# A change to a kernel

A Trainium2 kernel in raw Bass. Each change is traced through the code before it is run; then its result is given, and at the end why.

## The inputs

From the reference program:

~~~python
kernel_name = 'mk_xattn_seq_d1_seqx_r2_03d48e'
~~~

The reference program's inputs, by name, type and shape:

~~~text
x: float32 [4, 1024, 1024]
ctx_2048: float32 [4, 1601, 1024]
mask_Bx1xSxS2_ff0: float32 [4, 1, 1024, 1601]
L0_xattn_Wq: float32 [1024, 1024]
L0_xattn_bq: float32 [1024]
L0_xattn_Wk: float32 [1024, 256]
L0_xattn_bk: float32 [256]
L0_xattn_Wv: float32 [1024, 256]
L0_xattn_bv: float32 [256]
L0_xattn_Wo: float32 [1024, 1024]
L0_xattn_bo: float32 [1024]
L0_xattn_gamma: float32 [1024]
L0_xattn_beta: float32 [1024]
~~~

## The kernel

This version passes the check below. Parts that the changes do not touch are left out, as marked.

~~~python
from contextlib import ExitStack
import numpy as np
import concourse.bass as bass
from concourse import mybir
F32 = mybir.dt.float32
F32R = mybir.dt.float32r
ALU = mybir.AluOpType
ACT = mybir.ActivationFunctionType
P = 128
B, L, H = 4, 1024, 1024
S = 1601
NH, KVH, HD = 32, 8, 32
G = NH // KVH
KV = KVH * HD
KT = H // P
SCALE = float(HD) ** -0.5
# ... lines 17 to 26 stand in the diff
ST = -(-S // P)
SLAST = S - (ST - 1) * P
STACK = 3 * HD
SHIFT = STACK + 3
OQ = 256
MT = B * L // P
FMAX = 3.0e38
FAR = 1.0e37
SPAD = 1604
HALVES = ((0, 400, 400), (800, 1202, 402))
def xattn_program(nc, x, ctx_kv, mask, wq, bq, wk, bk, wv, bv, wo, bo, gamma, beta, out):
    x_flat = x.rearrange("b l h -> (b l) h")
    ctx_flat = ctx_kv.rearrange("b s h -> (b s) h")
# ... lines 40 to 46 stand in the diff
    r_dram = nc.dram_tensor("reciprocals", [NSTEP, G, LQ], F32, kind="Internal").ap()
    with ExitStack() as whole:
        ident = whole.enter_context(nc.sbuf_tensor("ident", [P, P], F32))
        mask_sum = whole.enter_context(nc.sbuf_tensor("mask_sum", [P, MT], F32))
        project(nc, x_flat, ctx_flat, mask_flat, wq, bq, wk, bk, wv, bv, q_dram, k_dram, v_dram, ident, mask_sum)
# ... lines 52 to 57 stand in the diff
        def sem(name):
            return held.enter_context(nc.semaphore(name))
# ... lines 60 to 114 stand in the diff
        full = [sb(f"full{i}", [P, XC]) for i in range(2)]
# ... lines 116 to 125 stand in the diff
        sum_done = sem("sum_done")
        sum_read = sem("sum_read")
        part_hi = sem("part_hi")
# ... lines 129 to 339 stand in the diff
    NROW = G * LQ // P
    LEAD = 6
    LAG = 2
    POOL = (0, 1, 3, 4, 6, 7, 9, 10)
    REST = tuple(st for st in range(ST) if st not in POOL)
    RINGS = (4, 2)
    SUMS_AT = 2
    PACE = [(1, 1, 0, 1) if st == SUMS_AT or (st - LAG) % ST in REST else (1, 0, 1, 0) for st in range(ST)]
    assert sum(map(sum, PACE)) == 2 * NROW
    MIXED_AT, DENOM_AT = 2, 3
    TURN_AT = 10
    NPOOL = len(POOL) - 1
    QB = 4
    NLT = LQ // P
    NB = L // LQ
    def ring(st):
        return (POOL, RINGS[0], 0) if st in POOL else (REST, RINGS[1], RINGS[0])
    def buffer(s, st):
        tiles, size, first = ring(st)
        return first + (s * len(tiles) + tiles.index(st)) % size
    def tile_before(s, st):
        tiles, size, _ = ring(st)
        n = s * len(tiles) + tiles.index(st) - size
        return n // len(tiles), tiles[n % len(tiles)]
    with ExitStack() as held:
        def sb(name, shape, dt=F32):
            return held.enter_context(nc.sbuf_tensor(name, shape, dt))
        def sem(name):
            return held.enter_context(nc.semaphore(name))
        q_sb = [sb(f"q_sb{i}", [SHIFT, G, LQ], F32R) for i in range(QB)]
        k_sb = [sb(f"k_sb{i}", [SHIFT, SPAD], F32R) for i in range(QB)]
        v_sb = [sb(f"v_sb{i}", [P, ST, HD]) for i in range(QB)]
        mask_max = sb("mask_max", [P, NLT, SPAD])
        mask_exp = sb("mask_exp", [P, NLT, S])
# ... lines 374 to 377 left out
        parts = sb("parts", [P, 3, NROW], F32R)
# ... lines 379 to 386 left out
        score = [held.enter_context(nc.psum_tensor(f"score{i}", [P, 2, 512], F32)) for i in range(2)]
        logit = [held.enter_context(nc.psum_tensor(f"logit{i}", [P, LQ], F32)) for i in range(2)]
        mixed = held.enter_context(nc.psum_tensor("mixed", [P, LQ], F32))
# ... lines 390 to 394 left out
        mask_in = [sem(f"mask_in{i}") for i in range(NLT)]
# ... lines 396 to 406 left out
        turn_done = sem("turn_done2")
# ... lines 408 to 410 left out
        exp_done = sem("exp_done")
# ... lines 412 to 417 left out
        mixed_stored = [sem(f"mixed_stored{i}") for i in range(2)]
        denom_stored = [sem(f"denom_stored{i}") for i in range(2)]
        LOGITS0, MIX0, MAX0 = QB * ST * G, QB * ST, 2 * NROW
        block = held.enter_context(nc.Block())
        @block.sync
        def _(sp):
            sp.wait_ge(flag_done, 1)
            any_mask = sp.value_load(flag[0:1, 0:1], min_val=0, max_val=1)
            def load_step(b, lq, n):
                a, j = b * NB + lq, n % QB
                step = a * KVH + n
                sp.wait_ge(logit_done, step * (ST * G) + ST * G)
                sp.sem_inc(sync_seen, 1)
                for r, part in enumerate((0, 1, 0)):
# ... lines 432 to 438 stand in the diff
                cols = slice(n * HD, (n + 1) * HD)
                sp.dma_start(v_sb[j][:, 0:ST - 1, :], v_dram[bass.ds(b * S, (ST - 1) * P), cols].rearrange("(t p) d -> p t d", p=P)).then_inc(v_in[j], 16)
                sp.dma_start(v_sb[j][0:SLAST, ST - 1, :], v_dram[bass.ds(b * S + (ST - 1) * P, SLAST), cols]).then_inc(v_in[j], 16)
            def load_mask(a, lt):
                sp.wait_ge(max_done, a * (2 * NROW * KVH) + 2 * G * (lt + 1))
                sp.sem_inc(sync_seen, 1)
                sp.dma_start(mask_max[:, lt, 0:S], mask_flat[bass.ds(a * LQ + lt * P, P), :]).then_inc(mask_in[lt], 16)
            def mask_landed(a, lt):
                sp.wait_ge(mask_in[lt], a * 16 + 16)
                sp.sem_inc(mask_ready[lt], KVH // QUAD)
            def load_mask_exp(a):
                with sp.If(any_mask > 0):
                    sp.wait_ge(logit_done, a * (KVH * ST * G) + LOGITS0)
                    sp.sem_inc(sync_seen, 1)
                    for lt in range(NLT):
                        sp.dma_start(mask_exp[:, lt, :], mask_flat[bass.ds(a * LQ + lt * P, P), :]).then_inc(mask_exp_in, 16)
            def shift(step, j):
                sp.wait_ge(turn_copied, step + 1)
                sp.sem_inc(sync_seen, 1)
# ... lines 458 to 460 left out
            def store(step, par):
                sp.wait_ge(mixed_copied, step + 1)
                sp.sem_inc(sync_seen, 1)
                sp.dma_start(a_dram[bass.ds(step, 1)].rearrange("a p l -> (a p) l"), mixed_sb[par][:]).then_inc(mixed_stored[par], 16)
                sp.wait_ge(denom_copied, step + 1)
                sp.sem_inc(sync_seen, 1)
                sp.dma_start(d_dram[bass.ds(step, 1)].rearrange("a h l -> (a h) l"), denom_sb[par][0:P:HD, :]).then_inc(denom_stored[par], 16)
            def batch(b, first=False, last=False):
                for lq in range(NB):
                    for n in range(KVH):
                        a = b * NB + lq
                        step = a * KVH + n
# ... lines 473 to 481 left out
                        final = last and lq == NB - 1
# ... lines 483 to 510 left out
        def _(pool):
# ... lines 512 to 519 left out
            def add(quad, s, n):
                step, st = quad * QUAD + s, POOL[n + 1]
                pool.wait_ge(exp_done, quad * (QUAD * ST * G) + (s * ST + st + 1) * G)
                if n == 0:
                    pool.wait_ge(denom_done, step + 1)
                    first = weights[buffer(s, POOL[0])]
                else:
                    pool.wait_ge(pool_added, step * NPOOL + n)
                    first = sum_pool[s % 2]
                nc.gpsimd.tensor_tensor(sum_pool[s % 2][:], first[:], weights[buffer(s, st)][:], ALU.add).then_inc(pool_added, 1)
            pool.wait_ge(flag_done, 1)
            any_mask = pool.value_load(flag[0:1, 0:1], min_val=0, max_val=1)
            with pool.Fori(0, NLQ) as a:
                with pool.If(any_mask > 0):
                    pool.wait_ge(mask_exp_in, a * (16 * NLT) + 16 * NLT)
                    pool.sem_inc(mask_exp_seen, 1)
                    nc.gpsimd.tensor_scalar(mask_exp[:], mask_exp[:], -FAR, None, ALU.max).then_inc(mask_exp_ready, KVH // QUAD)
                for q in range(KVH // QUAD):
                    for s in range(QUAD):
                        for n in range(NPOOL):
                            add(a * (KVH // QUAD) + q, s, n)
        @block.tensor
        def _(pe):
            pe.sem_inc(logit_done, LOGITS0)
            pe.sem_inc(mix_done, MIX0)
            pe.sem_inc(denom_done, 2)
            pe.wait_ge(const_done, 2 + 2 * QB)
            pe.wait_ge(count_done, 1)
            nc.tensor.matmul(denom[0:1, 0:1], count[:], ones[:, 0:1], start=True, stop=True).then_inc(total_done, 1)
            def scores(quad, m, j):
                buf, k = m // NROW % QB, m % NROW
                lt, h = k // G, k % G
                if k == 0 and j == 0:
                    pe.wait_ge(qk_in[buf], quad * 96 + 96 * (m // (NROW * QUAD) + 1))
                if not (isinstance(quad, int) and quad * QUAD * NROW + m == 0):
                    pe.wait_ge(max_done, quad * (2 * QUAD * NROW) + (2 * m + j - 1 + MAX0))
                s0, s1, w = HALVES[j]
                for c, start in enumerate((s0, s1)):
                    last = nc.tensor.matmul(score[j][:, c, 0:w], q_sb[buf][0:STACK, h, lt * P:(lt + 1) * P], k_sb[buf][0:STACK, start:start + w], start=True, stop=True)
                last.then_inc(score_done, 1)
            def turn(quad, s):
# ... lines 561 to 567 stand in the diff
                n = (s * ST + st) * G + h
                if st == 0 and h == 0:
                    pe.wait_ge(shift_in[s], quad * 48 + 48)
                    if masked:
                        pe.wait_ge(mask_exp_ready, quad + 1)
                if not (isinstance(quad, int) and quad == 0 and n < 2):
                    pe.wait_ge(exp_done, quad * (QUAD * ST * G) + (n - 1))
                if st == TURN_AT + 1 and h == 0:
                    step = quad * QUAD + s
                    pe.wait_ge(turn_copied, NSTEP if isinstance(step, int) and step == NSTEP - 1 else step + 2)
                w = min(P, S - st * P)
                keys = slice(st * P, st * P + w)
                bank = logit[h % 2]
                if masked:
                    for lt in range(NLT):
                        nc.tensor.matmul(bank[0:w, lt * P:(lt + 1) * P], mask_exp[:, lt, keys], ident[:], start=(lt == 0), stop=False, skip_group_check=True)
                nc.tensor.matmul(bank[0:w, :], k_sb[s][:, keys], q_sb[s][:, h, :], start=not masked, stop=True, skip_group_check=masked).then_inc(logit_done, 1)
            def sum_heads(out, lhs, rhs, w, start, stop, a=0, b=LQ):
                for h in range(G):
                    last = nc.tensor.matmul(out[h * HD:(h + 1) * HD, a:b], lhs, rhs[0:w, h, a:b], start=start, stop=stop, skip_group_check=b - a < LQ)
                return last
            def mix(quad, tile, a=0, b=LQ):
                s, st = tile // ST % QUAD, tile % ST
                if a == 0:
                    if st == 0:
                        pe.wait_ge(v_in[s], quad * 32 + 32)
                        if not (isinstance(quad, int) and quad * QUAD + s == 0):
                            pe.wait_ge(mixed_copied, quad * QUAD + s)
                    pe.wait_ge(exp_done, quad * (QUAD * ST * G) + (tile + 1) * G)
                w = min(P, S - st * P)
                last = sum_heads(mixed, v_sb[s][0:w, st, :], weights[buffer(s, st)], w, st == 0 and a == 0, st == ST - 1, a, b)
                if b == LQ:
                    last.then_inc(mix_done, 1)
            def total(quad, tile):
                s, st = tile // ST % QUAD, tile % ST
                if st == REST[0] and not (isinstance(quad, int) and quad * QUAD + s == 0):
                    pe.wait_ge(denom_copied, quad * QUAD + s)
                pe.wait_ge(exp_done, quad * (QUAD * ST * G) + (tile + 1) * G)
                w = min(P, S - st * P)
                sum_heads(denom, ones[0:w, :], weights[buffer(s, st)], w, st == REST[0], False)
            def denominators(step, par):
                pe.wait_ge(pool_added, step * NPOOL + NPOOL)
                sum_heads(denom, ones[:], sum_pool[par], P, False, True).then_inc(denom_done, 1)
# ... lines 611 to 656 left out
        def _(dve):
# ... lines 658 to 662 left out
            def maxima(quad, m, j):
# ... lines 664 to 672 left out
                s0, _, w = HALVES[j]
                half, whole = half_max[:, m % 2:m % 2 + 1], row_max[m // NROW % 2][:, h, lt:lt + 1]
# ... lines 675 to 708 left out
        def _(act):
# ... lines 710 to 712 left out
            def exponents(quad, s, st, h):
                n = (s * ST + st) * G + h
                before, old = tile_before(s, st)
# ... lines 716 to 754 left out
def output(nc, x_flat, wo, bo, gamma, beta, a_dram, d_dram, r_dram, out_flat):
    NT = OQ // P
    NOB = B * L // OQ
    with ExitStack() as held:
        def sb(name, shape, dt=F32):
            return held.enter_context(nc.sbuf_tensor(name, shape, dt))
        def sem(name):
            return held.enter_context(nc.semaphore(name))
# ... lines 763 to 776 left out
        acc = [held.enter_context(nc.psum_tensor(f"acc{i}", [P, 2, 512], F32)) for i in range(NT)]
        w_in, rows_in = sem("wo_in"), sem("rows_const_in")
        w_hi_done, w_lo_done = sem("wo_hi_done"), sem("wo_lo_done")
# ... lines 780 to 793 left out
        final = sem("final")
        stored = sem("out_stored")
        free = [sem(f"total_free{i}") for i in range(NT)]
        block = held.enter_context(nc.Block())
        @block.sync
        def _(sp):
            sp.dma_start(dens[:], d_dram.rearrange("a h l -> (a h l)").rearrange("(p n) -> p n", p=P)).then_inc(dens_in, 16)
            sp.dma_start(wo_raw[:], wo.rearrange("(t p) n -> p t n", p=P)).then_inc(w_in, 16)
            for row, src in ((bo_row, bo), (gamma_row, gamma), (beta_row, beta)):
                sp.dma_start(row[:], src.partition_broadcast(P)).then_inc(rows_in, 16)
            sp.wait_ge(dens_recip, 1)
            sp.dma_start(r_dram.rearrange("a h l -> (a h l)").rearrange("(p n) -> p n", p=P), dens[:]).then_inc(dens_out, 16)
            sp.wait_ge(dens_out, 16)
            def load_block(i, j):
                sp.wait_ge(a_lo_done, i * 2 + (j + 1))
                cols = slice(j * OQ, (j + 1) * OQ)
                sp.dma_start(a_in[j][:], a_dram[bass.ds(i * KVH, KVH), :, cols].rearrange("k p l -> p k l")).then_inc(a_landed[j], 16)
                for h in range(G):
                    sp.dma_start(r_in[j][h * HD:(h + 1) * HD], r_dram[bass.ds(i * KVH, KVH), h, cols].partition_broadcast(HD)).then_inc(a_landed[j], 16)
            def load_x(i, j):
                for t in range(NT):
                    sp.wait_ge(total_done, i * (2 * NT) + (j * NT + t + 1))
                    sp.dma_start(resid[t][:], x_flat[bass.ds(i * (2 * OQ) + (j * OQ + t * P), P), :]).then_inc(x_landed[t], 16)
            for j in range(2):
                load_block(0, j)
            with sp.Fori(0, NOB // 2 - 1) as i:
                for j in range(2):
                    load_x(i, j)
                    load_block(i + 1, j)
            for j in range(2):
                load_x(NOB // 2 - 1, j)
        @block.tensor
        def _(pe):
            pe.sem_inc(proj_done, 2 * NT)
            pe.wait_ge(w_lo_done, KVH)
            with pe.Fori(0, NOB // 2) as i:
                for j in range(2):
                    pe.wait_ge(a_lo_done, i * 2 + (j + 3))
                    for t in range(NT):
                        pe.wait_ge(total_done, i * (2 * NT) + (j * NT + t + 1))
                        cols = slice(t * P, (t + 1) * P)
                        for n in range(2):
                            out_cols = slice(n * 512, (n + 1) * 512)
                            terms = [(a, w, k) for a, w in ((a_hi[j], wo_hi), (a_lo[j], wo_hi), (a_hi[j], wo_lo)) for k in range(KVH)]
                            for m, (a, w, k) in enumerate(terms):
                                last = nc.tensor.matmul(acc[t][:, n, :], a[:, k, cols], w[:, k, out_cols], start=(m == 0), stop=(m == len(terms) - 1))
                        last.then_inc(proj_done, 1)
        @block.scalar
        def _(act):
            act.wait_ge(w_in, 16)
            for k in range(KVH):
                nc.scalar.copy(wo_hi[:, k, :], wo_raw[:, k, :]).then_inc(w_hi_done, 1)
            act.wait_ge(eps_done, 1)
            def split_hi(pair, j):
                act.wait_ge(normed_done, pair * 2 + (j + 1))
                act.wait_ge(proj_done, (pair * 2 + j) * NT + NT)
                nc.scalar.copy(a_hi[j][:], a_in[j][:]).then_inc(a_hi_done, 1)
            def deviations(pair, j):
                for t in range(NT):
                    act.wait_ge(chain, ((pair * 2 + j) * NT + (t + 1)) * 3)
                    nc.scalar.activation(spread[t][:, 0:1], moments[t][:, 1:2], ACT.Sqrt, bias=eps[:]).then_inc(std_done, 1)
            split_hi(0, 0)
            with act.Fori(0, NOB // 2 - 1) as i:
                split_hi(i, 1)
                deviations(i, 0)
                split_hi(i + 1, 0)
                deviations(i, 1)
            split_hi(NOB // 2 - 1, 1)
            deviations(NOB // 2 - 1, 0)
            deviations(NOB // 2 - 1, 1)
# ... lines 864 to 875 left out
            def split_lo(i, j):
                dve.wait_ge(a_hi_done, i * 2 + (j + 1))
                nc.vector.tensor_tensor(a_lo[j][:], a_in[j][:], a_hi[j][:].bitcast(F32), ALU.subtract).then_inc(a_lo_done, 1)
# ... lines 879 to 911 left out
        def _(pool):
            nc.gpsimd.memset(eps[:], EPS).then_inc(eps_done, 1)
            for t in range(NT):
                pool.sem_inc(free[t], 1)
            pool.wait_ge(rows_in, 48)
            def add_bias(i, j, t):
                pool.wait_ge(x_landed[t], i * 32 + (j * 16 + 16))
                nc.gpsimd.tensor_tensor(resid[t][:], resid[t][:], bo_row[:], ALU.add).then_inc(resid_done, 1)
            with pool.Fori(0, NOB // 2) as i:
                for j in range(2):
                    for t in range(NT):
                        add_bias(i, j, t)
                    for t in range(NT):
                        n = i * (2 * NT) + (j * NT + t)
                        pool.wait_ge(scaled, n * 2 + 2)
                        nc.gpsimd.tensor_tensor(total[t][:], total[t][:], beta_row[:], ALU.add).then_inc(final, 1)
                        pool.wait_ge(final, n + 1)
                        pool.dma_start(out_flat[bass.ds(i * (2 * OQ) + (j * OQ + t * P), P), :], total[t][:]).then_inc(stored, 16)
                        pool.wait_ge(stored, n * 16 + 16)
                        pool.sem_inc(free[t], 1)
# ... lines 932 to 945 left out
~~~

## The check

Each version is built for the chip and then run in the instruction-level simulator with its race detector on. The run must end, and the outputs must be finite and agree with the reference within bounds. A version can fail by a data race, a semaphore race, a deadlock, NaN or inf, wrong values, a read of memory that it has not written, or a refusal by the build. The simulator fills memory that was never written with NaN and refuses most reads of bytes that still belong to an earlier tile.

## Change 1, to the kernel above

~~~diff
--- before.py
+++ after.py
@@ -17,10 +17,7 @@
 EPS = 1e-6
 XC = 512
 NXC = B * L // XC
-CC = 402
-CSTART = (0, 400, 800, S - CC)
-NCC = len(CSTART)
-VSUB = (0, 128, 256, CC - P)
+NCC = -(-B * S // XC)
 LQ = 512
 NLQ = B * L // LQ
 NSTEP = NLQ * KVH
@@ -40,7 +37,7 @@
     mask_flat = mask.rearrange("b o l s -> (b o l) s")
     out_flat = out.rearrange("b l h -> (b l) h")
     q_dram = nc.dram_tensor("q_parts", [NLQ, KVH, 2, P, LQ], F32, kind="Internal").ap()
-    k_dram = nc.dram_tensor("k_parts", [B, 2, KV, S], F32, kind="Internal").ap()
+    k_dram = nc.dram_tensor("k_parts", [2, KV, B * S], F32, kind="Internal").ap()
     v_dram = nc.dram_tensor("v_rows", [B * S, KV], F32, kind="Internal").ap()
     a_dram = nc.dram_tensor("weighted", [NSTEP, P, LQ], F32, kind="Internal").ap()
     d_dram = nc.dram_tensor("denominators", [NSTEP, G, LQ], F32, kind="Internal").ap()
@@ -52,6 +49,34 @@
         attend(nc, mask_flat, q_dram, k_dram, v_dram, a_dram, d_dram, ident, mask_sum)
         output(nc, x_flat, wo, bo, gamma, beta, a_dram, d_dram, r_dram, out_flat)
 def project(nc, x_flat, ctx_flat, mask_flat, wq, bq, wk, bk, wv, bv, q_dram, k_dram, v_dram, ident, mask_sum):
+    XG, KG = KT, KV // P
+    CG = KG + XC // P
+    BESIDE = {"x": [(t,) for t in range(KT)], "ctx": [(0, 1), (2, 3), (4,), (5,), (6,), (7,)]}
+    HALF = H // 2
+    MPC = MT // NXC
+    def chunk(kind, c):
+        return c if kind == "ctx" else c + NCC
+    def sums(kind, c):
+        return c * CG if kind == "ctx" else c * XG + NCC * CG
+    def parts(kind, c):
+        return c * KG if kind == "ctx" else c * XG + NCC * KG
+    def start(c):
+        return B * S - XC if isinstance(c, int) and c == NCC - 1 else c * XC
+    def bank(kind, par, g):
+        return ((par * CG if kind == "ctx" else NCC * CG) + g) % 4
+    def final(kind, c):
+        return kind == "x" and isinstance(c, int) and c == NXC - 1
+    def all_chunks(engine, step):
+        with engine.Fori(0, NCC // 2 - 1) as i:
+            for par in range(2):
+                step("ctx", i * 2 + par, par)
+        for c in range(NCC - 3, NCC):
+            step("ctx", c, c % 2)
+        with engine.Fori(0, NXC // 2 - 1) as i:
+            for par in range(2):
+                step("x", i * 2 + par, (par + NCC) % 2)
+        for c in range(NXC - 2, NXC):
+            step("x", c, (c + NCC) % 2)
     with ExitStack() as held:
         def sb(name, shape, dt=F32):
             return held.enter_context(nc.sbuf_tensor(name, shape, dt))
@@ -60,55 +85,9 @@
         wq_hi, wq_lo = sb("wq_hi", [P, KT, H], F32R), sb("wq_lo", [P, KT, H], F32R)
         wk_hi, wk_lo = sb("wk_hi", [P, KT, KV], F32R), sb("wk_lo", [P, KT, KV], F32R)
         wv_hi, wv_lo = sb("wv_hi", [P, KT, KV], F32R), sb("wv_lo", [P, KT, KV], F32R)
-        bq_col, bk_col = sb("bq_col", [P, KT]), sb("bk_col", [P, KV // P])
+        bq_col, bk_col = sb("bq_col", [P, KT]), sb("bk_col", [P, KG])
         bq_scaled = sb("bq_scaled", [P, KT])
         bv_row = sb("bv_row", [P, KV])
-        with ExitStack() as staging:
-            w_raw = staging.enter_context(nc.sbuf_tensor("w_raw", [P, KT, H], F32))
-            kv_raw = staging.enter_context(nc.sbuf_tensor("kv_raw", [P, 2, KT, KV], F32))
-            wq_in, wk_in, wv_in, bias_in = (staging.enter_context(nc.semaphore(n)) for n in ("wq_in", "wk_in", "wv_in", "bias_in"))
-            w_hi_done, w_lo_done = (staging.enter_context(nc.semaphore(n)) for n in ("w_hi_done", "w_lo_done"))
-            ident_zero, ident_done = (staging.enter_context(nc.semaphore(n)) for n in ("ident_zero", "ident_done"))
-            parts = (
-                (wq_in, w_raw[:], wq_hi, wq_lo),
-                (wk_in, kv_raw[:, 0], wk_hi, wk_lo),
-                (wv_in, kv_raw[:, 1], wv_hi, wv_lo),
-            )
-            block = staging.enter_context(nc.Block())
-            @block.sync
-            def _(sp):
-                sp.dma_start(w_raw[:], wq.rearrange("(t p) n -> p t n", p=P)).then_inc(wq_in, 16)
-                sp.dma_start(kv_raw[:, 0], wk.rearrange("(t p) n -> p t n", p=P)).then_inc(wk_in, 16)
-                sp.dma_start(kv_raw[:, 1], wv.rearrange("(t p) n -> p t n", p=P)).then_inc(wv_in, 16)
-                with nc.allow_non_contiguous_dma(reason="biases by column"):
-                    sp.dma_start(bq_col[:], bq.rearrange("(c p) -> p c", p=P)).then_inc(bias_in, 16)
-                    sp.dma_start(bk_col[:], bk.rearrange("(c p) -> p c", p=P)).then_inc(bias_in, 16)
-                sp.dma_start(bv_row[:], bv.partition_broadcast(P)).then_inc(bias_in, 16)
-            @block.scalar
-            def _(act):
-                for raw_in, raw, hi, _ in parts:
-                    act.wait_ge(raw_in, 16)
-                    for t in range(KT):
-                        nc.scalar.copy(hi[:, t, :], raw[:, t, :]).then_inc(w_hi_done, 1)
-            @block.vector
-            def _(dve):
-                n = 0
-                for _, raw, hi, lo in parts:
-                    for t in range(KT):
-                        n += 1
-                        dve.wait_ge(w_hi_done, n)
-                        nc.vector.tensor_tensor(lo[:, t, :], raw[:, t, :], hi[:, t, :].bitcast(F32), ALU.subtract).then_inc(w_lo_done, 1)
-                dve.wait_ge(bias_in, 48)
-                nc.vector.tensor_scalar(bq_scaled[:], bq_col[:], SCALE, None, ALU.mult).then_inc(w_lo_done, 1)
-                dve.wait_ge(w_lo_done, 3 * KT + 1)
-            @block.gpsimd
-            def _(pool):
-                nc.gpsimd.memset(ident[:], 0.0).then_inc(ident_zero, 1)
-                pool.wait_ge(ident_zero, 1)
-                nc.gpsimd.affine_select(out=ident[:], in_=ident[:], compare_op=ALU.not_equal, fill=1.0, base=0,
-                                        pattern=[[-1, P]], channel_multiplier=1).then_inc(ident_done, 1)
-                pool.wait_ge(ident_done, 1)
-        MPC = MT // (B * NCC)
         rows = sb("rows", [P, XC // P, H])
         t_hi = [sb(f"t_hi{i}", [P, KT, XC], F32R) for i in range(2)]
         t_lo = [sb(f"t_lo{i}", [P, KT, XC], F32R) for i in range(2)]
@@ -116,10 +95,21 @@
         o_hi = [sb(f"o_hi{i}", [P, XC], F32R) for i in range(2)]
         o_lo = [sb(f"o_lo{i}", [P, XC], F32R) for i in range(2)]
         v_out = [sb(f"v_out{i}", [P, KV]) for i in range(2)]
-        mask_tile = [sb(f"mask_tile{i}", [P, S]) for i in range(MPC)]
+        landing = sb("landing", [P, 2 * S])
+        LAND = 2 * S // H
         turned = [held.enter_context(nc.psum_tensor(f"turned{i}", [P, XC], F32)) for i in range(2)]
         summed = [held.enter_context(nc.psum_tensor(f"summed{i}", [P, XC], F32)) for i in range(4)]
-        rows_in = sem("rows_in")
+        w_pieces = [(w.rearrange("(t p) n -> p t n", p=P)[:, t:t + n], hi[:, t:t + n, :], lo[:, t:t + n, :])
+                    for w, hi, lo, n in ((wk, wk_hi, wk_lo, H // KV), (wv, wv_hi, wv_lo, H // KV), (wq, wq_hi, wq_lo, 1))
+                    for t in range(0, KT, n)]
+        KVW = 2 * KT * KV // H
+        W_RUNS = (range(KVW), range(KVW, KVW + 3), range(KVW + 3, KVW + 6), range(KVW + 6, len(w_pieces)))
+        w_in = [sem(f"w_in{i}") for i in range(LAND)]
+        w_hi_done, w_lo_done = sem("w_hi_done"), sem("w_lo_done")
+        bias_in = sem("bias_in")
+        bias_done = sem("bias_done")
+        ident_zero, ident_done = sem("ident_zero"), sem("ident_done")
+        rows_in = [sem(f"rows_in{i}") for i in range(2)]
         turn_done = sem("turn_done")
         hi_done = sem("hi_done")
         lo_done = sem("lo_done")
@@ -129,211 +119,217 @@
         part_lo = sem("part_lo")
         part_stored = sem("part_stored")
         v_stored = sem("v_stored")
-        mask_in = sem("mask_tile_in")
+        mask_in = [sem(f"mask_tile_in{i}") for i in range(2)]
         mask_summed = sem("mask_summed")
         mask_seen = sem("mask_seen")
         part_free = [sem(f"part_free{i}") for i in range(2)]
         v_free = [sem(f"v_free{i}") for i in range(2)]
-        XG, CG = KT, KV // P + len(VSUB)
-        NX_SLICE, NX_SUM, NX_PART = NXC * KT, NXC * XG, NXC * XG // 2
-        def slices(kind, c):
-            return c * KT if kind == "x" else c * KT + NX_SLICE
-        def sums(kind, c):
-            return c * XG if kind == "x" else c * CG + NX_SUM
-        def landed(kind, c):
-            return c * 16 + 16 if kind == "x" else c * 32 + (16 * NXC + 32)
-        def width(kind):
-            return XC if kind == "x" else CC
         block = held.enter_context(nc.Block())
         @block.sync
         def _(sp):
-            def load_x(c):
-                sp.dma_start(rows[:], x_flat[bass.ds(c * XC, XC), :].rearrange("(t p) h -> p t h", p=P)).then_inc(rows_in, 16)
-            load_x(0)
-            with sp.Fori(1, NXC) as c:
-                sp.wait_ge(turn_done, c * KT)
-                load_x(c)
-            with sp.Fori(0, B) as b:
-                for n, start in enumerate(CSTART):
-                    sp.wait_ge(turn_done, b * (NCC * KT) + (NX_SLICE + n * KT))
-                    sp.dma_start(rows[:, 0:3, :], ctx_flat[bass.ds(b * S + start, 3 * P), :].rearrange("(t p) h -> p t h", p=P)).then_inc(rows_in, 16)
-                    sp.dma_start(rows[0:CC - 3 * P, 3, :], ctx_flat[bass.ds(b * S + (start + 3 * P), CC - 3 * P), :]).then_inc(rows_in, 16)
+            def load(kind, c, half):
+                u = chunk(kind, c)
+                if not (isinstance(u, int) and u == 0):
+                    sp.wait_ge(turn_done, u * KT + (half - 1) * KT // 2)
+                src, first = (ctx_flat, start(c)) if kind == "ctx" else (x_flat, c * XC)
+                cols = slice(half * HALF, (half + 1) * HALF)
+                sp.dma_start(rows[:, :, cols], src[bass.ds(first, XC), cols].rearrange("(t p) h -> p t h", p=P)).then_inc(rows_in[half], 16)
+            def load_mask(c, j):
+                tile = c * MPC + j
+                sp.wait_ge(mask_summed, tile + 1)
+                sp.dma_start(landing[:, j % 2 * S:(j % 2 + 1) * S], mask_flat[bass.ds(tile * P, P), :]).then_inc(mask_in[j % 2], 16)
+            def step(kind, c, par):
+                turns = kind == "ctx" and isinstance(c, int) and c == NCC - 1
+                following = ("x", 0) if turns else (kind, c + 1)
+                for half in range(2):
+                    if kind == "x":
+                        for j in ((0, 1, 2), (3,))[half]:
+                            load_mask(c, j)
+                    if not final(kind, c):
+                        load(*following, half)
+                if turns:
+                    sp.wait_ge(w_lo_done, len(w_pieces))
+            for half in range(2):
+                load("ctx", 0, half)
+            with nc.allow_non_contiguous_dma(reason="biases by column"):
+                sp.dma_start(bq_col[:], bq.rearrange("(c p) -> p c", p=P)).then_inc(bias_in, 16)
+                sp.dma_start(bk_col[:], bk.rearrange("(c p) -> p c", p=P)).then_inc(bias_in, 16)
+            sp.dma_start(bv_row[:], bv.partition_broadcast(P)).then_inc(bias_in, 16)
+            all_chunks(sp, step)
         @block.tensor
         def _(pe):
-            pe.sem_inc(sum_done, 2 * XG)
-            def turn(kind, c):
-                n0 = slices(kind, c)
-                pe.wait_ge(rows_in, landed(kind, c))
-                for t in range(KT):
-                    pe.wait_ge(lo_done, n0 + (t + 1))
-                    for at in range(0, width(kind), P):
-                        w = min(P, width(kind) - at)
-                        last = nc.tensor.transpose(turned[t % 2][:, at:at + w], rows[0:w, at // P, t * P:(t + 1) * P], ident[0:w, 0:w])
-                    last.then_inc(turn_done, 1)
+            pe.sem_inc(sum_done, 1)
+            pe.wait_ge(ident_done, 1)
+            def turn(u, t):
+                if t % (KT // 2) == 0:
+                    pe.wait_ge(rows_in[t // (KT // 2)], u * 16 + 16)
+                pe.wait_ge(lo_done, u * KT + (t + 1))
+                for a in range(XC // P):
+                    last = nc.tensor.transpose(turned[t % 2][:, a * P:(a + 1) * P], rows[:, a, t * P:(t + 1) * P], ident[:])
+                last.then_inc(turn_done, 1)
             def three(acc, pairs):
-                n = 0
-                for lhs, rhs in pairs:
+                for n, (lhs, rhs) in enumerate(pairs):
                     last = nc.tensor.matmul(acc, lhs, rhs, start=(n == 0), stop=(n == len(pairs) - 1))
-                    n += 1
                 last.then_inc(sum_done, 1)
-            def multiply(kind, c, par):
-                n0, g = sums(kind, c), 0
-                off = 0 if kind == "x" else par * CG
-                pe.wait_ge(lo_done, slices(kind, c) + (KT + 2))
+            def step(kind, c, par):
+                u = chunk(kind, c)
                 hi, lo = t_hi[par], t_lo[par]
-                w_hi, w_lo, tiles = (wq_hi, wq_lo, KT) if kind == "x" else (wk_hi, wk_lo, KV // P)
-                for ct in range(tiles):
-                    pe.wait_ge(sum_read, n0 + (g + 1))
-                    cols = slice(ct * P, (ct + 1) * P)
-                    three(summed[(off + g) % 4][:, 0:width(kind)],
-                          [(w[:, t, cols], m[:, t, 0:width(kind)]) for w, m in ((w_hi, hi), (w_hi, lo), (w_lo, hi)) for t in range(KT)])
-                    g += 1
-                if kind == "ctx":
-                    for v0 in VSUB:
-                        pe.wait_ge(sum_read, n0 + (g + 1))
-                        three(summed[(off + g) % 4][:, 0:KV],
-                              [(m[:, t, v0:v0 + P], w[:, t, :]) for m, w in ((hi, wv_hi), (lo, wv_hi), (hi, wv_lo)) for t in range(KT)])
-                        g += 1
-            turn("x", 0)
+                for g, beside in enumerate(BESIDE[kind]):
+                    if not final(kind, c):
+                        for t in beside:
+                            turn(u + 1, t)
+                    if g == 0:
+                        pe.wait_ge(lo_done, u * KT + (KT + 2))
+                    pe.wait_ge(sum_read, sums(kind, c) + (g + 1))
+                    acc = summed[bank(kind, par, g)]
+                    if kind == "x" or g < KG:
+                        w_hi, w_lo = (wq_hi, wq_lo) if kind == "x" else (wk_hi, wk_lo)
+                        cols = slice(g * P, (g + 1) * P)
+                        three(acc[:], [(w[:, t, cols], m[:, t, :]) for w, m in ((w_hi, hi), (w_hi, lo), (w_lo, hi)) for t in range(KT)])
+                    else:
+                        cols = slice((g - KG) * P, (g - KG + 1) * P)
+                        three(acc[:, 0:KV], [(m[:, t, cols], w[:, t, :]) for m, w in ((hi, wv_hi), (lo, wv_hi), (hi, wv_lo)) for t in range(KT)])
+            for t in range(KT):
+                turn(0, t)
+            pe.wait_ge(w_lo_done, KVW)
+            with pe.Fori(0, NCC // 2 - 1) as i:
+                for par in range(2):
+                    step("ctx", i * 2 + par, par)
+            for c in range(NCC - 3, NCC):
+                step("ctx", c, c % 2)
+            pe.wait_ge(w_lo_done, len(w_pieces))
             with pe.Fori(0, NXC // 2 - 1) as i:
                 for par in range(2):
-                    turn("x", i * 2 + (par + 1))
-                    multiply("x", i * 2 + par, par)
-            turn("x", NXC - 1)
-            multiply("x", NXC - 2, 0)
-            turn("ctx", 0)
-            multiply("x", NXC - 1, 1)
-            with pe.Fori(0, B * NCC // 2 - 1) as i:
-                for par in range(2):
-                    turn("ctx", i * 2 + (par + 1))
-                    multiply("ctx", i * 2 + par, par)
-            turn("ctx", B * NCC - 1)
-            multiply("ctx", B * NCC - 2, 0)
-            multiply("ctx", B * NCC - 1, 1)
+                    step("x", i * 2 + par, (par + NCC) % 2)
+            for c in range(NXC - 2, NXC):
+                step("x", c, (c + NCC) % 2)
         @block.scalar
         def _(act):
-            def split_hi(kind, c, par):
-                n0 = slices(kind, c)
-                before = c * XG + XG if kind == "x" else (c + 9) * XG if isinstance(c, int) and c < 2 else c * CG + (NX_SUM + 2 * XG - CG)
-                act.wait_ge(sum_done, before)
-                for t in range(KT):
-                    act.wait_ge(turn_done, n0 + (t + 1))
-                    nc.scalar.copy(t_hi[par][:, t, 0:width(kind)], turned[t % 2][:, 0:width(kind)]).then_inc(hi_done, 1)
-            def parts_hi(kind, c, par):
-                n0 = sums(kind, c) + 2 * XG
-                off = 0 if kind == "x" else par * CG
-                if kind == "ctx":
-                    if not (isinstance(c, int) and c == 0):
-                        act.wait_ge(mask_summed, c * MPC)
-                    for j in range(MPC):
-                        act.dma_start(mask_tile[j][:], mask_flat[bass.ds(c * (MPC * P) + j * P, P), :]).then_inc(mask_in, 16)
-                for g in range(KT if kind == "x" else KV // P):
-                    act.wait_ge(sum_done, n0 + (g + 1))
-                    seq = c * (XG // 2) + g // 2 if kind == "x" else c + NX_PART
-                    act.wait_ge(part_free[g % 2], seq + 1)
-                    acc = summed[(off + g) % 4][:, 0:width(kind)]
-                    if kind == "x":
-                        ins = nc.scalar.activation(o_hi[g % 2][:, 0:XC], acc, ACT.Identity, bias=bq_scaled[:, g:g + 1], scale=SCALE)
-                    else:
-                        ins = nc.scalar.activation(o_hi[g % 2][:, 0:CC], acc, ACT.Identity, bias=bk_col[:, g:g + 1])
-                    ins.then_inc(part_hi, 1)
-            split_hi("x", 0, 0)
-            with act.Fori(0, NXC // 2 - 1) as i:
-                for par in range(2):
-                    split_hi("x", i * 2 + (par + 1), 1 - par)
-                    parts_hi("x", i * 2 + par, par)
-            split_hi("x", NXC - 1, 1)
-            parts_hi("x", NXC - 2, 0)
-            split_hi("ctx", 0, 0)
-            parts_hi("x", NXC - 1, 1)
-            split_hi("ctx", 1, 1)
-            parts_hi("ctx", 0, 0)
-            with act.Fori(0, B * NCC // 2 - 1) as i:
-                split_hi("ctx", i * 2 + 2, 0)
-                parts_hi("ctx", i * 2 + 1, 1)
-                split_hi("ctx", i * 2 + 3, 1)
-                parts_hi("ctx", i * 2 + 2, 0)
-            parts_hi("ctx", B * NCC - 1, 1)
+            def landed(n):
+                hi = w_pieces[n][1]
+                return landing[:, n % LAND * H:(n % LAND + 1) * H].rearrange("p (t n) -> p t n", t=hi.shape[1])
+            def load_weights(pieces):
+                for n in pieces:
+                    if n >= LAND:
+                        act.wait_ge(w_lo_done, n - LAND + 1)
+                    act.dma_start(landed(n), w_pieces[n][0]).then_inc(w_in[n % LAND], 16)
+            def split_weights_hi(pieces):
+                for n in pieces:
+                    act.wait_ge(w_in[n % LAND], n // LAND * 16 + 16)
+                    nc.scalar.copy(w_pieces[n][1], landed(n)).then_inc(w_hi_done, 1)
+            load_weights(range(LAND))
+            def split_hi(u, t, par):
+                act.wait_ge(turn_done, u * KT + (t + 1))
+                nc.scalar.copy(t_hi[par][:, t, :], turned[t % 2][:]).then_inc(hi_done, 1)
+            def step(kind, c, par):
+                u, n0 = chunk(kind, c), sums(kind, c)
+                act.wait_ge(sum_done, n0 + 1)
+                for g, beside in enumerate(BESIDE[kind]):
+                    if not final(kind, c):
+                        for t in beside:
+                            split_hi(u + 1, t, 1 - par)
+                    if kind == "ctx" and isinstance(c, int) and g == 2:
+                        split_weights_hi(W_RUNS[c - NCC + 4])
+                    if kind == "x" or g < KG:
+                        act.wait_ge(sum_done, n0 + (g + 2))
+                        act.wait_ge(part_free[g % 2], c + 1 if kind == "ctx" else c * (XG // 2) + (NCC + g // 2 + 1))
+                        acc = summed[bank(kind, par, g)][:]
+                        if kind == "x":
+                            ins = nc.scalar.activation(o_hi[g % 2][:], acc, ACT.Identity, bias=bq_scaled[:, g:g + 1], scale=SCALE)
+                        else:
+                            ins = nc.scalar.activation(o_hi[g % 2][:], acc, ACT.Identity, bias=bk_col[:, g:g + 1])
+                        ins.then_inc(part_hi, 1)
+                if kind == "ctx" and isinstance(c, int) and c < NCC - 1:
+                    load_weights(W_RUNS[c - NCC + 5])
+            for t in range(KT):
+                split_hi(0, t, 0)
+            split_weights_hi(range(KVW - LAND))
+            load_weights(range(LAND, KVW))
+            split_weights_hi(range(KVW - LAND, KVW))
+            load_weights(W_RUNS[1])
+            act.wait_ge(bias_in, 48)
+            act.wait_ge(bias_done, 1)
+            all_chunks(act, step)
         @block.vector
         def _(dve):
             dve.sem_inc(lo_done, 2)
             dve.sem_inc(sum_read, 4)
-            def split_lo(kind, c, par):
-                n0 = slices(kind, c)
-                for t in range(KT):
-                    dve.wait_ge(hi_done, n0 + (t + 1))
-                    w = width(kind)
-                    nc.vector.tensor_tensor(t_lo[par][:, t, 0:w], turned[t % 2][:, 0:w], t_hi[par][:, t, 0:w].bitcast(F32), ALU.subtract).then_inc(lo_done, 1)
-            def parts_lo(kind, c, par):
-                n0 = sums(kind, c)
-                p0 = c * XG if kind == "x" else c * (KV // P) + NXC * XG
-                off = 0 if kind == "x" else par * CG
-                w, tiles = (XC, KT) if kind == "x" else (CC, KV // P)
-                for g in range(tiles):
-                    dve.wait_ge(part_hi, p0 + (g + 1))
-                    acc = summed[(off + g) % 4][:, 0:w]
-                    if kind == "x":
-                        ins = nc.vector.tensor_scalar(full[g % 2][:, 0:w], acc, SCALE, bq_scaled[:, g:g + 1], ALU.mult, ALU.add)
+            dve.sem_inc(mask_summed, 2)
+            def split_lo(u, t, par):
+                dve.wait_ge(hi_done, u * KT + (t + 1))
+                nc.vector.tensor_tensor(t_lo[par][:, t, :], turned[t % 2][:], t_hi[par][:, t, :].bitcast(F32), ALU.subtract).then_inc(lo_done, 1)
+            def split_weights_lo(pieces):
+                for n in pieces:
+                    _, hi, lo = w_pieces[n]
+                    dve.wait_ge(w_hi_done, n + 1)
+                    raw = landing[:, n % LAND * H:(n % LAND + 1) * H].rearrange("p (t n) -> p t n", t=hi.shape[1])
+                    nc.vector.tensor_tensor(lo, raw, hi.bitcast(F32), ALU.subtract).then_inc(w_lo_done, 1)
+            def sum_mask(c, j):
+                dve.wait_ge(mask_in[j % 2], c * (8 * MPC) + (j // 2 + 1) * 16)
+                dve.sem_inc(mask_seen, 1)
+                nc.vector.tensor_reduce(mask_sum[:, bass.ds(c * MPC + j, 1)], landing[:, j % 2 * S:(j % 2 + 1) * S], mybir.AxisListType.X, ALU.add,
+                                        apply_absolute_value=True).then_inc(mask_summed, 1)
+            def step(kind, c, par):
+                u, n0 = chunk(kind, c), sums(kind, c)
+                for g, beside in enumerate(BESIDE[kind]):
+                    if not final(kind, c):
+                        for t in beside:
+                            split_lo(u + 1, t, 1 - par)
+                    if kind == "ctx" and isinstance(c, int) and g == 2:
+                        split_weights_lo(W_RUNS[c - NCC + 4])
+                    acc = summed[bank(kind, par, g)]
+                    if kind == "x" or g < KG:
+                        dve.wait_ge(part_hi, parts(kind, c) + (g + 1))
+                        if kind == "x":
+                            ins = nc.vector.tensor_scalar(full[g % 2][:], acc[:], SCALE, bq_scaled[:, g:g + 1], ALU.mult, ALU.add)
+                        else:
+                            ins = nc.vector.tensor_scalar(full[g % 2][:], acc[:], bk_col[:, g:g + 1], None, ALU.add)
+                        ins.then_inc(sum_read, 1)
+                        dve.wait_ge(sum_read, n0 + (g + 5))
+                        nc.vector.tensor_tensor(o_lo[g % 2][:], full[g % 2][:], o_hi[g % 2][:].bitcast(F32), ALU.subtract).then_inc(part_lo, 1)
                     else:
-                        ins = nc.vector.tensor_scalar(full[g % 2][:, 0:w], acc, bk_col[:, g:g + 1], None, ALU.add)
-                    ins.then_inc(sum_read, 1)
-                    dve.wait_ge(sum_read, n0 + (g + 5))
-                    nc.vector.tensor_tensor(o_lo[g % 2][:, 0:w], full[g % 2][:, 0:w], o_hi[g % 2][:, 0:w].bitcast(F32), ALU.subtract).then_inc(part_lo, 1)
-                if kind == "ctx":
-                    for j in range(len(VSUB)):
-                        g = tiles + j
-                        dve.wait_ge(sum_done, n0 + (g + 1 + 2 * XG))
-                        dve.wait_ge(v_free[j % 2], c * 2 + (j // 2 + 1))
-                        nc.vector.tensor_tensor(v_out[j % 2][:], summed[(off + g) % 4][:, 0:KV], bv_row[:], ALU.add).then_inc(sum_read, 1)
-                    dve.wait_ge(mask_in, c * (16 * MPC) + 16 * MPC)
-                    dve.sem_inc(mask_seen, MPC)
-                    for j in range(MPC):
-                        nc.vector.tensor_reduce(mask_sum[:, bass.ds(c * MPC + j, 1)], mask_tile[j][:], mybir.AxisListType.X, ALU.add, apply_absolute_value=True).then_inc(mask_summed, 1)
-            split_lo("x", 0, 0)
-            with dve.Fori(0, NXC // 2 - 1) as i:
-                for par in range(2):
-                    split_lo("x", i * 2 + (par + 1), 1 - par)
-                    parts_lo("x", i * 2 + par, par)
-            split_lo("x", NXC - 1, 1)
-            parts_lo("x", NXC - 2, 0)
-            split_lo("ctx", 0, 0)
-            parts_lo("x", NXC - 1, 1)
-            with dve.Fori(0, B * NCC // 2 - 1) as i:
-                for par in range(2):
-                    split_lo("ctx", i * 2 + (par + 1), 1 - par)
-                    parts_lo("ctx", i * 2 + par, par)
-            split_lo("ctx", B * NCC - 1, 1)
-            parts_lo("ctx", B * NCC - 2, 0)
-            parts_lo("ctx", B * NCC - 1, 1)
-            dve.wait_ge(mask_summed, MT)
+                        j = g - KG
+                        dve.wait_ge(sum_done, n0 + (g + 2))
+                        dve.wait_ge(v_free[j % 2], c * (XC // P // 2) + (j // 2 + 1))
+                        nc.vector.tensor_tensor(v_out[j % 2][:], acc[:, 0:KV], bv_row[:], ALU.add).then_inc(sum_read, 1)
+                    if kind == "x" and g % 2:
+                        sum_mask(c, g // 2)
+            for t in range(KT):
+                split_lo(0, t, 0)
+            split_weights_lo(W_RUNS[0])
+            dve.wait_ge(bias_in, 48)
+            nc.vector.tensor_scalar(bq_scaled[:], bq_col[:], SCALE, None, ALU.mult).then_inc(bias_done, 1)
+            dve.wait_ge(bias_done, 1)
+            all_chunks(dve, step)
+            dve.wait_ge(mask_summed, 2 + MT)
         @block.gpsimd
         def _(pool):
+            nc.gpsimd.memset(ident[:], 0.0).then_inc(ident_zero, 1)
+            pool.wait_ge(ident_zero, 1)
+            nc.gpsimd.affine_select(out=ident[:], in_=ident[:], compare_op=ALU.not_equal, fill=1.0, base=0,
+                                    pattern=[[-1, P]], channel_multiplier=1).then_inc(ident_done, 1)
             for i in range(2):
                 pool.sem_inc(part_free[i], 1)
                 pool.sem_inc(v_free[i], 1)
-            with pool.Fori(0, NXC) as c:
-                for g in range(KT):
-                    pool.wait_ge(part_lo, c * XG + (g + 1))
+            def step(kind, c, par):
+                p0 = parts(kind, c)
+                for g in range(XG if kind == "x" else KG):
+                    pool.wait_ge(part_lo, p0 + (g + 1))
                     for n, part in enumerate((o_hi, o_lo)):
-                        dst = q_dram[bass.ds(c, 1), g, n].rearrange("a p l -> (a p) l")
+                        if kind == "x":
+                            dst = q_dram[bass.ds(c, 1), g, n].rearrange("a p l -> (a p) l")
+                        else:
+                            dst = k_dram[n, g * P:(g + 1) * P, bass.ds(start(c), XC)]
                         pool.dma_start(dst, part[g % 2][:].bitcast(F32)).then_inc(part_stored, 16)
-                    pool.wait_ge(part_stored, c * (32 * XG) + 32 * (g + 1))
+                    pool.wait_ge(part_stored, p0 * 32 + 32 * (g + 1))
                     pool.sem_inc(part_free[g % 2], 1)
-            with pool.Fori(0, B) as b:
-                for n, start in enumerate(CSTART):
-                    for g in range(KV // P):
-                        seq = NXC * XG + n * (KV // P) + g + 1
-                        pool.wait_ge(part_lo, b * (NCC * KV // P) + seq)
-                        for m, part in enumerate((o_hi, o_lo)):
-                            dst = k_dram[bass.ds(b, 1), m, g * P:(g + 1) * P, start:start + CC].rearrange("b p s -> (b p) s")
-                            pool.dma_start(dst, part[g % 2][:, 0:CC].bitcast(F32)).then_inc(part_stored, 16)
-                        pool.wait_ge(part_stored, b * (32 * NCC * KV // P) + 32 * seq)
-                        pool.sem_inc(part_free[g % 2], 1)
-                    for j, v0 in enumerate(VSUB):
-                        pool.wait_ge(sum_read, b * (NCC * CG) + (NX_SUM + n * CG + KV // P + j + 1 + 4))
-                        pool.dma_start(v_dram[bass.ds(b * S + (start + v0), P), :], v_out[j % 2][:]).then_inc(v_stored, 16)
-                        pool.wait_ge(v_stored, b * (16 * NCC * len(VSUB)) + 16 * (n * len(VSUB) + j + 1))
+                if kind == "ctx":
+                    for j in range(XC // P):
+                        pool.wait_ge(sum_read, sums(kind, c) + (KG + j + 1 + 4))
+                        pool.dma_start(v_dram[bass.ds(start(c) + j * P, P), :], v_out[j % 2][:]).then_inc(v_stored, 16)
+                        pool.wait_ge(v_stored, c * (16 * XC // P) + 16 * (j + 1))
                         pool.sem_inc(v_free[j % 2], 1)
+            all_chunks(pool, step)
 def attend(nc, mask_flat, q_dram, k_dram, v_dram, a_dram, d_dram, ident, mask_sum):
     QUAD = 4
     NQUAD = NSTEP // QUAD
@@ -432,7 +428,7 @@
                     src = q_dram[bass.ds(a, 1), n, part].rearrange("a (h d) l -> (a d) h l", d=HD)
                     sp.dma_start(q_sb[j][r * HD:(r + 1) * HD].bitcast(F32), src).then_inc(qk_in[j], 16)
                 for r, part in enumerate((0, 0, 1)):
-                    src = k_dram[bass.ds(b, 1), part, n * HD:(n + 1) * HD, :].rearrange("b d s -> (b d) s")
+                    src = k_dram[part, n * HD:(n + 1) * HD, bass.ds(b * S, S)]
                     sp.dma_start(k_sb[j][r * HD:(r + 1) * HD, 0:S].bitcast(F32), src).then_inc(qk_in[j], 16)
                 sp.wait_ge(mix_done, step * ST + ST)
                 sp.sem_inc(sync_seen, 1)
@@ -561,7 +557,7 @@
                 step = quad * QUAD + s
                 pe.wait_ge(rest_done, step * 4 + 4)
                 if not (isinstance(step, int) and step == 0):
-                    pe.wait_ge(exp_done, quad * (QUAD * ST * G) + ((s - 1) * ST + TURN_AT + 1) * G)
+                    pe.wait_ge(exp_done, quad * (QUAD * ST * G) + (((s - 1) * ST + TURN_AT) * G + 3))
                 pe.sem_inc(parts_seen, 1)
                 nc.tensor.transpose(logit[0][0:3 * NROW, 0:P], parts[:].bitcast(F32).rearrange("p a r -> p (a r)"), ident[:]).then_inc(turn_done, 1)
             def logits(quad, s, st, h, masked):
~~~

### Trace

1. Hunks in order.
   - Constants: NCC becomes ceil(6404/512) = 13.
   - `k_dram` becomes [2, KV, B*S].
   - `project` gains `BESIDE`, `chunk`, `sums`, `parts`, `start`, `bank`, `final` and `all_chunks`.
   - The weight staging block goes. Its work moves into the main block through `landing`, `w_pieces`, `w_in[0..2]`, `w_hi_done`, `w_lo_done`, `bias_done` and `ident_done`.
   - `mask_tile` becomes two halves of `landing`, while `rows_in` and `mask_in` become pairs.
   - All five engine programs of `project` are rewritten, with ctx chunks before x chunks.
   - `attend`: the k load takes a flat column slice, and the wait of `turn` on `exp_done` drops by one head.

2. Is there space? Per partition, the weights take 98304 B, rows 16384, t_hi and t_lo 65536, full/o_hi/o_lo 12288, v_out 2048, landing 2*1601*4 = 12808, bv_row 1024, the small columns 72, and ident with mask_sum 640. The sum is 209104 B against about 208 KiB (which the Trainium skill's SBUF page gives as usable). The old two mask tiles were also 12808 B. PSUM uses 2 + 4 banks. It fits.

3. Do the loops agree? `all_chunks` runs Fori 0..4, so ctx 0..9, then 10, 11, 12. It then runs x 0..5 by Fori and x 6, 7. PE writes out the same order. x 0 has parity (0+13)%2 = 1, following ctx 12 with parity 0. Chunk 12 starts at 5892, so rows 5892..6143 are stored twice. The pool waits for `part_stored` and `v_stored` in full after each group, so the second writes are ordered after the first.

4. Are the weights handled safely? LAND = 3202//1024 = 3 and there are twelve pieces: 0..3 for k and v, 4..11 for q. ACT loads 0, 1, 2, splits piece 0, and loads 3 after `w_lo_done` 1. It then splits 1..3 and loads 4..6 after 2, 3, 4. DVE reaches `split_weights_lo(W_RUNS[0])` right after chunk 0's splits, which nothing later holds up. Steps ctx 10, 11, 12 split 4..6, 7..9, 10..11, each group loaded one step before. PE waits for 4 before its ctx steps and 12 before x. The shapes are [128,4,256] and [128,1,1024] on both sides. SP waits for `w_lo_done` 12 before it puts masks into `landing`, and DVE's lo follows ACT's hi, so both readers are finished. This part holds.

5. Does the ctx stage run? SP's load of chunk u, half 0, waits for `turn_done` 8u-4, the first four turns of chunk u-1; half 1 waits for 8u. PE's `turn(u, t)` waits for `rows_in[t//4]` at 16u+16, so one load per half per chunk. In ctx step 0, PE turns chunk 1 beside the products of chunk 0, and SP's step 0 issues those loads with no other wait. `sum_done` starts at 1, and ACT's wait for n0+1 keeps t_hi of the other parity until the previous products end. `sum_read` starts at 4, matching four rotating banks: ctx advances 6 banks per chunk, giving 0 or 2 by parity; x starts at 78%4 = 2. These counts agree, and the ctx stage proceeds through chunk 12, where SP loads x 0 (chunk 13).

6. Now x step 0 on SP, u = 13. The lines are `for j in ((0, 1, 2), (3,))[half]: load_mask(c, j)` and then `load(*following, half)`. So masks 0, 1 and 2 come before x 1's half 0. `load_mask` has `sp.wait_ge(mask_summed, tile + 1)`, and `dve.sem_inc(mask_summed, 2)` gives the start value 2. Tiles 0 and 1 wait for 1 and 2 and pass at once. Tile 2 waits for 3, so it needs one completed `sum_mask`. That wait is needed for the slot, since tile 2 reuses half 0 of `landing`. The question is whether DVE can do that sum while SP stands here.

7. DVE in x step 0 runs g = 0 first. `BESIDE["x"][0]` is (0,), so it does `split_lo(14, 0, ...)`, whose wait is `hi_done` 14*8+1 = 113. The first `sum_mask` stands at the end of g = 1, under `if kind == "x" and g % 2`, after `split_lo(14, 1)` too. ACT's `split_hi(14, 0)` waits for `turn_done` 113. PE's `turn(14, 0)` waits for `rows_in[0]` at 14*16+16 = 240. By then SP has loaded half 0 of chunks 0..13, which is 14*16 = 224. The missing 16 come from `load("x", 1, 0)`, the line after `load_mask(0, 2)` in SP's own stream.

8. Is there another way out? `mask_summed` is raised only by DVE's initial 2 and by `sum_mask`. `rows_in[0]` is raised only by SP's `load`. The Trainium skill gives each engine its own instruction stream and ScalarE and VectorE strict FIFO queues, so DVE cannot pass its wait to reach the reduction. PE's blocked turn comes before the products of x 0, and `final` is false for c = 0, so the turn is not skipped. The cycle is closed: SP waits for DVE's sum, DVE for ACT's split, ACT for PE's turn, PE for SP's load. Timing does not enter into it.

9. The other operands of this stage, briefly. `sum_mask` waits for `mask_in[j%2]` at 32c + 16 or 32c + 32, which matches two loads per half per chunk. `part_free` for x, c*4 + 13 + g//2 + 1, continues the ctx count of 13 plus the initial 1. The DMAs on each counting semaphore are either separated by consumption or waited on in full. No race was found before x step 0.

10. The `attend` change: `turn` writes `logit[0]`, used by heads 0 and 2. The lowered wait, (...)*G + 3, is met when head 2 of key tile TURN_AT has its exponent done, the last use of that bank so far. Head 3 uses `logit[1]`. The k slice b*S..b*S+S matches the new layout. Both are sound, and neither is reached.

11. Weighing. The build has no visible cause for refusal, and the ctx stage is ordered. In the first x chunk the third mask load stands ahead of the row load that its own wait depends on, with `mask_summed` at 2 against 3 and `rows_in[0]` at 224 against 240. This happens on every schedule and precedes any output. The forecast is that the run stops in a deadlock in `project`.

Verdict before the run: it deadlocks (chance of passing: 3 in 100).

### Result

The version deadlocked.

~~~text
DeadlockException: Deadlock detected!
simulate(): machine quiescent with 7 timeline(s) still parked — deadlock:
  Core 0: PE waits for SP, SP waits for DVE, DVE waits for ACT, ACT waits for PE.
  The program has branches, so an instruction said to be still to come may never run.
  Core 0: PE is stuck at I-23765 (FusedRegOps, just before kernel.py:168): rows_in0 (Sem109) is 224 and must be >= 240. SP I-173 (DMACopy, kernel.py:136) would add 16, but comes 4 instructions after I-23744, where SP is stuck; 2 more instructions would add to it.
  Core 0: SP is stuck at I-23744 (FusedRegOps, just before kernel.py:140): mask_summed (Sem122) is 2 and must be >= 3. DVE I-3269 (TensorReduce, kernel.py:270) would add 1, but comes 14 instructions after I-3240, where DVE is stuck; 15 more instructions would add to it.
  Core 0: DVE is stuck at I-3240 (TensorTensor, kernel.py:260): hi_done (Sem112) is 112 and must be >= 113. ACT I-2677 (TensorCopy, kernel.py:223) would add 1, but ACT is stuck at it; 23 more instructions would add to it.
  Core 0: ACT is stuck at I-2677 (TensorCopy, kernel.py:223): turn_done (Sem111) is 112 and must be >= 113. PE I-1402 (Matmult, kernel.py:168) would add 1, but comes 4 instructions after I-23765, where PE is stuck; 23 more instructions would add to it.
  Core 0: PL is stuck at I-23826 (FusedRegOps, just before kernel.py:323): part_lo (Sem117) is 26 and must be >= 27. DVE I-3250 (TensorTensor, kernel.py:289) would add 1, but comes 4 instructions after I-3240, where DVE is stuck; 31 more instructions would add to it.
~~~

## Trying a fix

Steps 6 to 8 found this cycle: SP at `mask_summed` 2 of 3, PE at `rows_in0` 224 of 240, DVE and ACT between at 112 of 113. With the mask loads left in SP's stream, a repair must issue each row half before any mask wait that needs its turns; swapping the two statements keeps every slot wait.

~~~diff
--- before.py
+++ after.py
@@ -143,9 +143,9 @@
                 following = ("x", 0) if turns else (kind, c + 1)
                 for half in range(2):
+                    if not final(kind, c):
+                        load(*following, half)
                     if kind == "x":
                         for j in ((0, 1, 2), (3,))[half]:
                             load_mask(c, j)
-                    if not final(kind, c):
-                        load(*following, half)
                 if turns:
                     sp.wait_ge(w_lo_done, len(w_pieces))
~~~

Half 0 of the next chunk now waits only for turns of the previous step. Mask 2 needs the sum at g = 1 and mask 3 the one at g = 3, both served by half 0; half 1 follows mask 2, before g = 4 needs it. Counts, slots and space are unchanged. The remaining risk is a fault in the x stage or `attend`, which the stop hid; the x counts and the lowered `exp_done` wait recount correctly. Chance of passing: 88 in 100.

The patched version passed the check.

The run confirms that the x stage and `attend` now end with accepted outputs; the patched version was not run on a chip. The patch cures the fault: the row load really precedes the mask wait, and every slot wait stays. Half 1 still stands behind mask 2's wait, and half 0, from x step 1 on, stands behind mask 3's wait of the step before, so "waits only for turns" holds for its own wait alone. A half 0 loaded earlier serves both of these mask waits. By the code, keeping the old order of the two statements but splitting the masks as (0, 1) and (2, 3) would also open the ring. The `attend` hunk was not tested alone.

## Why change 1 failed

The deciding rule comes from the Trainium skill: each engine has its own instruction stream and the engines meet only through semaphores, so a load behind a wait in the same stream cannot help to meet it. Before the change the ring could not form here: ACT issued the mask loads in `parts_hi`, behind its own `mask_summed` wait, while SP's program in the same block issued only row loads. The waits are in the code, so a chip would hang too (not run).

The trace in hindsight. The forecast of the deadlock was right, and steps 6 to 8 decided it. Step 4 is false in "each group loaded one step before": pieces 7 to 9 are loaded in ctx 10 and pieces 10 and 11 in ctx 11, but pieces 4 to 6 are loaded by `load_weights(W_RUNS[1])` before `all_chunks` starts. Step 1 lists `sums` among what `project` gains, but the old `project` already defined it, with another formula. Neither slip touches the finding. Step 10, and with it the try's recount of the `exp_done` wait, rests partly on left-out lines, since the place where PE calls `turn` is not printed. The failing run shows the ctx stage running through; the patched version ran the later x stage and the `attend` edits without objection.

To carry over. When a change adds or reorders waits and other instructions in one engine's stream, check for each wait whether it can be met only with the help, direct or through the other engines, of an instruction that stands later in that same stream.
